# A change to a kernel

A Trainium2 kernel in raw Bass. Each change is traced through the code before it is run; then its result is given, and at the end why.

## The inputs

From the reference program:

~~~python
kernel_name = 'mk_macaron_d1_jaxref_r8_f81ab6'
~~~

The reference program's inputs, by name, type and shape:

~~~text
L0_attn_x: float32 [2, 1024, 128]
L0_attn_ln_g: float32 [2, 128]
L0_attn_ln_b: float32 [2, 128]
L0_attn_W_in: float32 [2, 256, 128]
L0_attn_b_in: float32 [2, 256]
L0_attn_W_h: float32 [2, 128, 128]
L0_attn_b_h: float32 [2, 128]
L0_attn_W_out: float32 [2, 128, 128]
L0_attn_b_out: float32 [2, 128]
L0_ffn_gate_w: float32 [8, 128]
L0_ffn_expert_gate: float32 [8, 352, 128]
L0_ffn_expert_up: float32 [8, 352, 128]
L0_ffn_expert_down: float32 [8, 128, 352]
L0_ffn_shared_gate: float32 [352, 128]
L0_ffn_shared_up: float32 [352, 128]
L0_ffn_shared_down: float32 [128, 352]
~~~

## The kernel

This version passes the check below. Parts that the changes do not touch are left out, as marked.

~~~python
from contextlib import ExitStack
import concourse.bass as bass
from concourse import mybir
F32 = mybir.dt.float32
F16 = mybir.dt.float16
U32 = mybir.dt.uint32
ALU = mybir.AluOpType
ACT = mybir.ActivationFunctionType
AX = mybir.AxisListType
P = 128
STEPS = 64
SEQS = 2
TOK = STEPS * SEQS
LAYERS = 2
EXPERTS = 8
FFNS = 1 + EXPERTS
START = (13, 24)
HALVES = 2 * STEPS
LEAD_HI, LEAD_LO = 3, 1
JOB0 = -15
SILU, MULTIPLY, DOWN = 4, dict(a=5, b=6), dict(a=8, b=9)
WEIGH, ACCUMULATE = dict(a=10, b=11), dict(a=11, b=12)
BASE_P0, BASE_P1, BASE_P2, BASE_FB, BASE_FA = 0, 27, 50, 55, 90
EPS = 1e-5
GUARD = 1e-20
X_SCALE = 16.0
W_SCALE = 64.0
UNSCALE = 1.0 / (X_SCALE * W_SCALE)
IN1 = dict(
    dve=["stats_x", "moments_x", "y", "stats_y", "moments_y", "normed"],
    pool=["eps_x", "rstd_x", "biased", "eps_y", "rstd_y", "gate", "saved"],
    pe=["turned", "projected"],
    act=["affine", "gate_tanh"])
IN2 = dict(
    dve=["y", "stats_y", "moments_y", "normed"],
    pool=["biased", "eps_y", "rstd_y", "gate"],
    pe=["read_out", "turned", "projected"],
    act=["affine", "gate_tanh"])
JOIN = dict(dve=["y", "x"], pool=[], pe=["read_out"], act=[])
FFN_IN = dict(
# ... lines 41 to 47 left out
    def __init__(self, n):
        self.static = n
    def parity(self, d):
        return (self.static + d) % 2
    def tile(self, d):
        return self.static + d
    def active(self, d, tiles):
        return 0 <= self.static + d < tiles
    def count(self, per, d, c, layer=0):
        return max(per * (self.static + d) + c, 0)
class Stage:
    def __init__(self, steps, sems):
        self.steps, self.sem = steps, sems
    def past(self, win, eng, step, d):
        steps = self.steps[eng]
        return win.count(len(steps), d, steps.index(step) + 1)
def macaron(nc, x, ln_g, ln_b, w_in, b_in, b_vh, b_h_row, w_h, w_out, b_out, gate_w, expert_gate,
            expert_up, expert_down, shared_gate, shared_up, shared_down, out):
    T = x.shape[1]
    TILES = T // STEPS
    F = shared_down.shape[0]
    CHUNKS = -(-F // P)
    CH = [min(P, F - c * P) for c in range(CHUNKS)]
    JOBS = FFNS * CHUNKS
    FIRST, LAST = -2, TILES + 2
    with ExitStack() as ctx:
        def sb(name, shape, dt=F32):
            return ctx.enter_context(nc.sbuf_tensor(name, shape, dt))
        def sem(name):
            return ctx.enter_context(nc.semaphore(name))
# ... lines 78 to 81 left out
        wi = sb("wi", [P, LAYERS, 2 * P])
        wh = sb("wh", [P, LAYERS, P])
        wo = sb("wo", [P, LAYERS, P])
# ... lines 85 to 92 left out
        ones = sb("ones", [P, TOK])
# ... lines 94 to 107 left out
        y0b = [sb(f"y0b{q}", [TOK, P]) for q in range(2)]
        y1b = [sb(f"y1b{q}", [TOK, P]) for q in range(2)]
        y0 = sb("y0", [TOK, P])
        y1 = sb("y1", [TOK, P])
        y2 = sb("y2", [TOK, P])
        hist = [[sb(f"hist{l}{q}", [P, TOK, 5]) for q in range(2)] for l in range(LAYERS)]
        gates = [[sb(f"gates{l}{q}", [P, TOK, 5]) for q in range(2)] for l in range(LAYERS)]
        u_tanh = [sb(f"u_tanh{l}", [P, TOK]) for l in range(LAYERS)]
        xn = [sb(f"xn{l}", [TOK, P]) for l in range(LAYERS)]
        xaT = [sb(f"xaT{l}", [P, TOK]) for l in range(LAYERS)]
# ... lines 118 to 127 left out
        zb = [[ctx.enter_context(nc.psum_tensor(f"zb{l}{q}", [P, 512], F32)) for q in range(2)]
              for l in range(LAYERS)]
        gu = [ctx.enter_context(nc.psum_tensor(f"gu{q}", [P, 2, 2 * TOK], F32)) for q in range(2)]
        dn = [ctx.enter_context(nc.psum_tensor(f"dn{q}", [P, 512], F32)) for q in range(2)]
        w_loaded = sem("w_loaded")
        gw_loaded = sem("gw_loaded")
        G_PARTS = [(0, 1)] + [(e, min(e + 2, FFNS)) for e in range(1, FFNS, 2)]
        D_PARTS = [(0, 1)] + [(e, min(e + 4, FFNS)) for e in range(1, FFNS, 4)]
# ... lines 136 to 138 left out
        out_stored = sem("out_stored")
        consts_dve = sem("consts_dve")
        consts_pool = sem("consts_pool")
        POOL_CONSTS = 17
        hi_made = sem("hi_made")
        lo_made = sem("lo_made")
        z_ready = [sem(f"z_ready{l}") for l in range(LAYERS)]
        c_ready = [sem(f"c_ready{l}") for l in range(LAYERS)]
        h_ready = [sem(f"h_ready{l}") for l in range(LAYERS)]
        gu_ready = sem("gu_ready")
        silu_ready = sem("silu_ready")
        hid_ready = {h: sem(f"hid_ready_{h}") for h in "ab"}
        dn_ready = sem("dn_ready")
        weighted_ready = {h: sem(f"weighted_ready_{h}") for h in "ab"}
        acc_done = {h: sem(f"acc_done_{h}") for h in "ab"}
        def stage(name, steps):
            return Stage(steps, {e: sem(f"{name}_{e}") for e, s in steps.items() if s})
        in1, in2, join = stage("in1", IN1), stage("in2", IN2), stage("join", JOIN)
        ffn_in = {h: stage(f"ffn_in_{h}", FFN_IN) for h in "ab"}
        block = ctx.enter_context(nc.Block())
        def windows(run, first=FIRST):
            for n in range(first, LAST + 1):
                run(Window(n))
        def rnn_step(win, l, slot):
            d = -l if slot >= START[l] else -1 - l
            return (d, (slot - START[l]) % STEPS) if win.active(d, TILES) else None
        begin = [JOB0 + j * HALVES // JOBS for j in range(JOBS)]
        def jobs_at(win, k, lag):
            for w in range(2):
                if k - w * HALVES - lag in begin and halves(win, w):
                    yield begin.index(k - w * HALVES - lag), w, halves(win, w)
        def splits_at(win, k, lead):
            if win.static in (-2, -1):
                for e in range(FFNS):
                    if begin[max(e * CHUNKS - lead, 0)] == k + (win.static + 1) * HALVES:
                        yield e
        def wide(win, w, e):
            n = win.static + w
            return 0 <= n <= TILES or n == TILES + 1 and e < FFNS // 2 + 1
        def halves(win, w):
            return [(h, d) for h, d in (("a", w + 1), ("b", w - 3)) if win.active(d, TILES)]
        def span(on):
            return slice(0 if on[0][0] == "a" else TOK, 2 * TOK if on[-1][0] == "b" else TOK)
        def at_step(buf, t):
            return buf[:, SEQS * t:SEQS * (t + 1), :].rearrange("p s c -> p (s c)")
        cols = {"a": slice(0, TOK), "b": slice(TOK, 2 * TOK)}
        rows = [slice(e * F + c * P, e * F + c * P + CH[c]) for e in range(FFNS) for c in range(CHUNKS)]
        @block.sync
        def _(sp):
            def window(win):
                d = 2
                if win.active(d, TILES):
                    sp.wait_ge(acc_done["a"], win.count(FFNS, 0, 1))
                    sp.wait_ge(ffn_in["a"].sem["dve"], ffn_in["a"].past(win, "dve", "normed", d - 1))
                    for s in range(SEQS):
                        t = win.tile(d)
                        src = x[s, bass.ds(t * STEPS, STEPS), :]
                        sp.dma_start(x0[win.parity(d)][s:TOK:SEQS, :], src)\
                          .then_inc(x_loaded, 16)
                d = -3
                if win.active(d, TILES):
                    sp.wait_ge(acc_done["b"], win.count(FFNS, d, FFNS))
                    sp.wait_ge(out_stored, win.count(32, d, 0))
                    for s in range(SEQS):
                        t = win.tile(d)
                        dst = out[s, bass.ds(t * STEPS, STEPS), :]
                        sp.dma_start(dst, acc_b[win.parity(d)][s:TOK:SEQS, :])\
                          .then_inc(out_stored, 16)
# ... lines 207 to 209 left out
            def load_gate_up(n):
                a, b = G_PARTS[n]
                for g, shared, routed in ((0, shared_gate, expert_gate), (1, shared_up, expert_up)):
                    src = shared if n == 0 else routed[:, (a - 1) * F:(b - 1) * F]
                    sp.dma_start(w32[g][:, a * F:b * F], src).then_inc(g_loaded[n], 16)
# ... lines 215 to 246 left out
        def _(pool):
            pool.memset(ident[:], 0.0).then_inc(consts_pool, 1)
            pool.memset(minus_half[:], -0.5).then_inc(consts_pool, 1)
            pool.memset(euler[:], 2.718281828459045).then_inc(consts_pool, 1)
            pool.iota(experts[:], pattern=[[1, EXPERTS]], base=0, channel_multiplier=0,
                      allow_small_or_imprecise_dtypes=True).then_inc(consts_pool, 1)
            pool.wait_ge(consts_pool, 4)
            pool.affine_select(out=ident[:], in_=ident[:], compare_op=ALU.not_equal, fill=1.0,
                               base=0, pattern=[[-1, P]], channel_multiplier=1)\
                .then_inc(consts_pool, 1)
            for l in range(LAYERS):
                for q in range(2):
                    pool.memset(gates[l][q][:], 0.0).then_inc(consts_pool, 1)
            for q in range(2):
                pool.memset(hidden[q][:, cols["b"]], 0.0).then_inc(consts_pool, 1)
                pool.memset(xs[q][:, :, cols["b"]], 0.0).then_inc(consts_pool, 1)
            pool.wait_ge(consts_pool, 13)
            for l in range(LAYERS):
                for q in range(2):
                    pool.memset(gates[l][q][:, :, 1], 1.0).then_inc(consts_pool, 1)
            pool.wait_ge(consts_pool, POOL_CONSTS)
            def rstd(win, stg, name, d, moments, suffix=""):
                pool.wait_ge(stg.sem["dve"], stg.past(win, "dve", moments, d))
                pool.tensor_scalar(ve[name][:], mv[name][:, 1:2], EPS, None, ALU.add).then_inc(stg.sem["pool"], 1)
                pool.wait_ge(stg.sem["pool"], stg.past(win, "pool", "eps" + suffix, d))
                pool.tensor_tensor(rs[name][:], ve[name][:], minus_half[:], ALU.pow).then_inc(stg.sem["pool"], 1)
            def gate_less_one(win, stg, l, d):
                q = win.parity(d)
                pool.wait_ge(stg.sem["act"], stg.past(win, "act", "gate_tanh", d))
                pool.tensor_scalar(gates[l][q][:, :, 2], u_tanh[l][:], 0.5, -0.5, ALU.mult, ALU.add).then_inc(stg.sem["pool"], 1)
            def route(win, h, k, base, d, q):
                stg, r = ffn_in[h], rt[h]
                if k == base + 19:
                    pool.wait_ge(stg.sem["dve"], stg.past(win, "dve", "top_logit", d))
                    pool.tensor_scalar(r["shifted"][:], r["logits"][:], r["top"][:, 0:1], None,
                                       ALU.subtract).then_inc(stg.sem["pool"], 1)
                    pool.wait_ge(stg.sem["pool"], stg.past(win, "pool", "shifted", d))
                    pool.tensor_tensor(r["exps"][:], euler[:], r["shifted"][:], ALU.pow).then_inc(stg.sem["pool"], 1)
                if k == base + 27:
                    pool.wait_ge(stg.sem["dve"], stg.past(win, "dve", "inv_total", d))
                    pool.tensor_scalar(r["probs"][:], r["exps"][:], r["inv"][:], None, ALU.mult).then_inc(stg.sem["pool"], 1)
                if k == base + 29:
                    pool.wait_ge(stg.sem["dve"], stg.past(win, "dve", "top_probs", d))
                    pool.tensor_tensor(r["pair"][:], r["ptop"][:, 0:1], r["ptop"][:, 1:2], ALU.add).then_inc(stg.sem["pool"], 1)
                    pool.wait_ge(stg.sem["pool"], stg.past(win, "pool", "pair", d))
                    pool.tensor_scalar(r["guarded"][:], r["pair"][:], GUARD, None, ALU.add).then_inc(stg.sem["pool"], 1)
                if k == base + 33:
                    pool.wait_ge(stg.sem["dve"], stg.past(win, "dve", "inv_pair", d))
                    pool.tensor_scalar(r["weights"][:], r["ptop"][:, 0:2], r["ipair"][:], 0.5,
                                       ALU.mult, ALU.mult).then_inc(stg.sem["pool"], 1)
                    pool.tensor_copy(r["index_f"][:], r["index"][:, 0:2]).then_inc(stg.sem["pool"], 1)
                    pool.wait_ge(stg.sem["pool"], stg.past(win, "pool", "index_f", d))
                    for n, name in enumerate(("first", "second")):
                        pool.tensor_scalar(r[name][:], experts[:], r["index_f"][:, n:n + 1],
                                           r["weights"][:, n:n + 1], ALU.is_equal, ALU.mult).then_inc(stg.sem["pool"], 1)
                    pool.wait_ge(stg.sem["pool"], stg.past(win, "pool", "second", d))
                    pool.tensor_tensor(comb[h][q][:], r["first"][:], r["second"][:], ALU.add).then_inc(stg.sem["pool"], 1)
# ... lines 304 to 314 left out
            def in_1(win, k, d):
                if k == BASE_P0 and win.static == 0:
                    pool.wait_ge(w_loaded, 16 * 10)
                if k == BASE_P0 + 2:
                    rstd(win, in1, "x", d, "moments_x", "_x")
                if k == BASE_P0 + 8:
                    pool.wait_ge(in1.sem["dve"], in1.past(win, "dve", "y", d))
                    pool.tensor_tensor(y0b[win.parity(d)][:], y0[:], bo[:, 0, :], ALU.add).then_inc(in1.sem["pool"], 1)
                if k == BASE_P0 + 10:
                    rstd(win, in1, "y0", d, "moments_y", "_y")
                if k == BASE_P0 + 23:
                    gate_less_one(win, in1, 0, d)
                if k == BASE_P2 + 6:
                    pool.wait_ge(join.sem["dve"], join.past(win, "dve", "x", d - 2))
                    pool.tensor_copy(x1[win.parity(d)][:], acc_a[win.parity(d)][:]).then_inc(in1.sem["pool"], 1)
            def in_2(win, k, d):
                if k == BASE_P1 + 4:
                    pool.wait_ge(in2.sem["dve"], in2.past(win, "dve", "y", d))
                    pool.tensor_tensor(y1b[win.parity(d)][:], y1[:], bo[:, 1, :], ALU.add).then_inc(in2.sem["pool"], 1)
                if k == BASE_P1 + 6:
                    rstd(win, in2, "y1", d, "moments_y", "_y")
                if k == BASE_P1 + 20:
                    gate_less_one(win, in2, 1, d)
            def window(win):
                for k in range(HALVES):
                    for h in "ab":
                        for j, w, on in jobs_at(win, k, ACCUMULATE[h]):
                            for hh, d in on:
                                if hh == h and j % CHUNKS == CHUNKS - 1:
                                    accumulate(win, h, w, d, j // CHUNKS)
                    if win.active(0, TILES):
                        in_1(win, k, 0)
                    if win.active(-1, TILES):
                        in_2(win, k, -1)
                    for h, base, d in (("b", BASE_FB, -2), ("a", BASE_FA, 2)):
                        if win.active(d, TILES):
                            if k == base + 2:
                                rstd(win, ffn_in[h], "f" + h, d, "moments")
                            route(win, h, k, base, d, win.parity(1))
            windows(window)
        @block.scalar
        def _(act):
            def split_high(e):
                for n, (a, b) in enumerate(G_PARTS):
                    if e == a:
                        act.wait_ge(g_loaded[n], 32)
                for g in range(2):
                    act.activation(w_hi[g][:, e * F:(e + 1) * F], w32[g][:, e * F:(e + 1) * F],
                                   ACT.Copy, scale=W_SCALE).then_inc(hi_made, 1)
            def drive_in(win, stg, l, k, base, d):
                q = win.parity(d)
                if k == base:
                    act.wait_ge(stg.sem["pe"], stg.past(win, "pe", "turned", d))
                    act.activation(xaT[l][:], zb[l][q][:, 3 * TOK:4 * TOK], ACT.Identity,
                                       scale=lng[:, l:l + 1], bias=lnb[:, l:l + 1]).then_inc(stg.sem["act"], 1)
                if k == base + 5:
                    act.wait_ge(stg.sem["pe"], stg.past(win, "pe", "projected", d))
                    act.activation(u_tanh[l][:], zb[l][q][:, TOK:2 * TOK], ACT.Tanh, scale=0.5,
                                       bias=half_bu[:, l:l + 1]).then_inc(stg.sem["act"], 1)
            def ffn_input(win, h, k, base, d, bank):
                stg = ffn_in[h]
                if k == base + 12:
                    act.wait_ge(stg.sem["pe"], stg.past(win, "pe", "turned", d))
                    act.activation(xs[win.parity(1)][:, 0, cols[h]], bank[:, 3 * TOK:4 * TOK],
                                       ACT.Copy, scale=X_SCALE).then_inc(stg.sem["act"], 1)
                if k == base + 13:
                    act.activation(fT[h][:], bank[:, 3 * TOK:4 * TOK], ACT.Copy).then_inc(stg.sem["act"], 1)
                if k == base + 17:
                    act.wait_ge(stg.sem["pe"], stg.past(win, "pe", "logits", d))
                    act.activation(rt[h]["logits"][:], bank[:, 2 * TOK:2 * TOK + EXPERTS],
                                       ACT.Copy).then_inc(stg.sem["act"], 1)
            def weigh(win, h, w, d, e):
                act.wait_ge(dn_ready, win.count(FFNS, w + 1, e + 1))
                if e == 1:
                    act.wait_ge(ffn_in[h].sem["pool"], ffn_in[h].past(win, "pool", "mix", d))
                act.wait_ge(acc_done[h], win.count(FFNS, d, e))
                weight = 0.5 if e == 0 else comb[h][win.parity(w)][:, e - 1:e]
                act.activation(weighted[h][:], dn[win.parity(w + e)][:, cols[h]], ACT.Copy,
                               scale=weight).then_inc(weighted_ready[h], 1)
            def window(win):
                if win.static == 0:
                    act.wait_ge(consts_dve, 4)
                for k in range(HALVES):
                    l = k % 2
                    for e in splits_at(win, k, LEAD_HI):
                        split_high(e)
                    at = rnn_step(win, l, k // 2)
                    if at:
                        d, t = at
                        act.wait_ge(z_ready[l], win.count(STEPS, d, t + 1, l))
                        z = zb[l][win.parity(d)][:, SEQS * t:SEQS * (t + 1)]
                        pd, pt = (d, t - 1) if t else (d - 1, STEPS - 1)
                        act.activation(
                            hist[l][win.parity(pd)][:, SEQS * pt:SEQS * (pt + 1), 3:5],
                            z.unsqueeze(2).to_broadcast([P, SEQS, 2]), ACT.Tanh, scale=-1.0)\
                           .then_inc(c_ready[l], 1)
                    for h in "ab":
                        for j, w, on in jobs_at(win, k, WEIGH[h]):
                            for hh, d in on:
                                if hh == h and j % CHUNKS == CHUNKS - 1:
                                    weigh(win, h, w, d, j // CHUNKS)
                    for j, w, on in jobs_at(win, k, SILU):
                        n, c = CH[j % CHUNKS], span(on)
                        act.wait_ge(gu_ready, win.count(JOBS, w + 1, j + 1))
                        act.activation(silu[win.parity(w + j)][0:n, c], gu[win.parity(w + j)][0:n, 0, c], ACT.Silu,
                                       scale=UNSCALE).then_inc(silu_ready, 1)
                    if win.active(0, TILES):
                        drive_in(win, in1, 0, k, BASE_P0 + 16, 0)
                    if win.active(-1, TILES):
                        drive_in(win, in2, 1, k, BASE_P1 + 13, -1)
                    if win.active(-2, TILES):
                        ffn_input(win, "b", k, BASE_FB, -2, zb[1][win.parity(-2)])
                    if win.active(2, TILES):
                        ffn_input(win, "a", k, BASE_FA, 2, zb[0][win.parity(1)])
            windows(window)
        @block.vector
        def _(dve):
            for l in range(LAYERS):
                dve.memset(at_step(hist[l][1], STEPS - 1), 0.0)
            dve.memset(bv_row[:], 0.0).then_inc(consts_dve, 1)
            dve.memset(ones[:], 1.0).then_inc(consts_dve, 1)
            def biases():
                dve.wait_ge(w_loaded, 16 * 10)
                dve.tensor_scalar(half_bu[:], bu[:], 0.5, None, ALU.mult).then_inc(consts_dve, 1)
                dve.tensor_tensor(bv_row[0:1, :, :], bv_row[0:1, :, :], bh_row[:], ALU.add)\
                   .then_inc(consts_dve, 1)
            def normalise(dst, src, name):
                return dve.tensor_scalar(dst[:], src[:], mv[name][:, 0:1], rs[name][:, 0:1],
                                         ALU.subtract, ALU.mult)
            def in_1(win, k, d):
                if k == BASE_P0:
                    dve.wait_ge(acc_done["a"], win.count(FFNS, d, FFNS))
                    dve.bn_stats(st["x"][:], acc_a[win.parity(d)][:]).then_inc(in1.sem["dve"], 1)
                if k == BASE_P0 + 1:
                    dve.wait_ge(in1.sem["dve"], in1.past(win, "dve", "stats_x", d))
                    dve.bn_aggr(mv["x"][:], st["x"][:]).then_inc(in1.sem["dve"], 1)
                if k == BASE_P0 + 7:
                    dve.wait_ge(in1.sem["pool"], in1.past(win, "pool", "rstd_x", d))
                    normalise(y0, acc_a[win.parity(d)], "x").then_inc(in1.sem["dve"], 1)
                if k == BASE_P0 + 8:
                    dve.wait_ge(in1.sem["dve"], in1.past(win, "dve", "y", d))
                    dve.bn_stats(st["y0"][:], y0[:]).then_inc(in1.sem["dve"], 1)
                if k == BASE_P0 + 9:
                    dve.wait_ge(in1.sem["dve"], in1.past(win, "dve", "stats_y", d))
                    dve.bn_aggr(mv["y0"][:], st["y0"][:]).then_inc(in1.sem["dve"], 1)
                if k == BASE_P0 + 13:
                    dve.wait_ge(in1.sem["pool"], in1.past(win, "pool", "rstd_y", d))
                    normalise(xn[0], y0, "y0").then_inc(in1.sem["dve"], 1)
            def in_2(win, k, d):
                if k == BASE_P1 + 3:
                    dve.wait_ge(in2.sem["pe"], in2.past(win, "pe", "read_out", d))
                    dve.wait_ge(in1.sem["pool"], in1.past(win, "pool", "biased", d))
                    dve.tensor_tensor(y1[:], zb[1][win.parity(d)][:, 2 * TOK:3 * TOK],
                                      y0b[win.parity(d)][:], ALU.add).then_inc(in2.sem["dve"], 1)
                if k == BASE_P1 + 4:
                    dve.wait_ge(in2.sem["dve"], in2.past(win, "dve", "y", d))
                    dve.bn_stats(st["y1"][:], y1[:]).then_inc(in2.sem["dve"], 1)
                if k == BASE_P1 + 5:
                    dve.wait_ge(in2.sem["dve"], in2.past(win, "dve", "stats_y", d))
                    dve.bn_aggr(mv["y1"][:], st["y1"][:]).then_inc(in2.sem["dve"], 1)
                if k == BASE_P1 + 10:
                    dve.wait_ge(in2.sem["pool"], in2.past(win, "pool", "rstd_y", d))
                    normalise(xn[1], y1, "y1").then_inc(in2.sem["dve"], 1)
            def join_x(win, k, d):
                if k == BASE_P2 + 2:
                    dve.wait_ge(join.sem["pe"], join.past(win, "pe", "read_out", d))
                    dve.wait_ge(in2.sem["pool"], in2.past(win, "pool", "biased", d))
                    dve.tensor_tensor(y2[:], zb[1][win.parity(d)][:, 2 * TOK:3 * TOK],
                                      y1b[win.parity(d)][:], ALU.add).then_inc(join.sem["dve"], 1)
                if k == BASE_P2 + 3:
                    dve.wait_ge(join.sem["dve"], join.past(win, "dve", "y", d))
                    dve.wait_ge(in1.sem["pool"], in1.past(win, "pool", "saved", d))
                    dve.tensor_tensor(x2[win.parity(d)][:], y2[:], x1[win.parity(d)][:], ALU.add).then_inc(join.sem["dve"], 1)
            def ffn_input(win, h, k, base, d):
                stg, r, name = ffn_in[h], rt[h], "f" + h
# ... lines 490 to 525 left out
            def split_low(e):
                for g in range(2):
                    dve.wait_ge(hi_made, 2 * e + g + 1)
                    part = slice(e * F, (e + 1) * F)
                    dve.scalar_tensor_tensor(out=w_lo[g][:, part], in0=w32[g][:, part],
                                             scalar=W_SCALE, in1=w_hi[g][:, part], op0=ALU.mult,
                                             op1=ALU.subtract).then_inc(lo_made, 1)
            def multiply(win, h, w, j):
                n, c = CH[j % CHUNKS], cols[h]
                if h == halves(win, w)[0][0]:
                    dve.wait_ge(silu_ready, win.count(JOBS, w + 1, j + 1))
                dve.scalar_tensor_tensor(out=hidden[win.parity(w + j)][0:n, c], in0=gu[win.parity(w + j)][0:n, 1, c],
                                         scalar=UNSCALE, in1=silu[win.parity(w + j)][0:n, c], op0=ALU.mult,
                                         op1=ALU.mult).then_inc(hid_ready[h], 1)
            def window(win):
                for k in range(HALVES):
                    l = k % 2
                    for e in splits_at(win, k, LEAD_LO):
                        split_low(e)
                    if win.static == -1 and k == HALVES - 20:
                        biases()
                    at = rnn_step(win, l, k // 2)
                    if at:
                        d, t = at
                        q = win.parity(d)
                        pd, pt = (d, t - 1) if t else (d - 1, STEPS - 1)
                        dve.wait_ge(c_ready[l], win.count(STEPS, d, t + 1, l))
                        if t == 0:
                            dve.wait_ge((in1, in2)[l].sem["pool"], (in1, in2)[l].past(win, "pool", "gate", d))
                        dve.tensor_tensor_scan(
                            out=at_step(hist[l][q], t)[:, 0:8],
                            data0=at_step(gates[l][q], t)[:, 0:8],
                            data1=at_step(hist[l][win.parity(pd)], pt)[:, 2:10],
                            initial=0.0, op0=ALU.mult, op1=ALU.subtract).then_inc(h_ready[l], 1)
                    for h in "ab":
                        for j, w, on in jobs_at(win, k, MULTIPLY[h]):
                            for hh, d in on:
                                if hh == h:
                                    multiply(win, h, w, j)
                    if win.active(0, TILES):
                        in_1(win, k, 0)
                    if win.active(-1, TILES):
                        in_2(win, k, -1)
                    if win.active(-2, TILES):
                        join_x(win, k, -2)
                        ffn_input(win, "b", k, BASE_FB, -2)
                    if win.active(2, TILES):
                        ffn_input(win, "a", k, BASE_FA, 2)
            windows(window)
        @block.tensor
        def _(pe):
            pe.wait_ge(consts_pool, 5)
            def project(win, stg, l, k, base, d):
# ... lines 579 to 591 left out
                if k == base + 5:
                    pe.matmul(bank[:, TOK:2 * TOK], wi[:, l, 0:P], xaT[l][:], start=False, stop=True,
                                  skip_group_check=True).then_inc(stg.sem["pe"], 1)
            def read_out(win, stg, l, k, base, d):
                if k == base:
                    q = win.parity(d)
                    if l == 0:
                        pe.wait_ge(ffn_in["b"].sem["act"], ffn_in["b"].past(win, "act", "logits_copied", d - 2))
                    pe.wait_ge(h_ready[l], win.count(STEPS, d, STEPS, l))
                    pe.matmul(zb[1][q][:, 2 * TOK:3 * TOK], hist[l][q][:, :, 2], wo[:, l, :], start=True, stop=True,
                                  skip_group_check=True).then_inc(stg.sem["pe"], 1)
            def ffn_input(win, h, k, base, d, bank):
                stg = ffn_in[h]
                if k == base + 10:
                    pe.wait_ge(stg.sem["dve"], stg.past(win, "dve", "normed", d))
                    pe.transpose(bank[:, 3 * TOK:4 * TOK], fn[h][:], ident[:]).then_inc(stg.sem["pe"], 1)
                if k == base + 15:
                    pe.wait_ge(stg.sem["act"], stg.past(win, "act", "full", d))
                    if win.static == FIRST:
                        pe.wait_ge(gw_loaded, 16)
                    pe.matmul(bank[:, 2 * TOK:2 * TOK + EXPERTS], fT[h][:], gw[:], start=True,
                                  stop=True, skip_group_check=True).then_inc(stg.sem["pe"], 1)
            def last_of(win, w, early):
                pairs = (("a", w + 1), ("b", w - 3))
                return [(h, d) for h, d in pairs
                        if win.active(d, TILES) or (early and win.static + d == TILES)]
            def gate_or_up(win, on, w, j, g, passes):
                e, ch = divmod(j, CHUNKS)
                n, q = CH[ch], win.parity(w + j)
                c = slice(0, 2 * TOK) if wide(win, w, e) else span(on)
                src = xs[win.parity(w)]
                if g == 0 and 0 in passes:
                    for h, d in last_of(win, w, j < 2):
                        pe.wait_ge(hid_ready[h], win.count(JOBS, d, j - 1))
                    if j == 0:
                        for h, d in on:
                            pe.wait_ge(ffn_in[h].sem["dve"], ffn_in[h].past(win, "dve", "low", d))
                if win.static + w == -1 and 0 in passes:
                    pe.wait_ge(lo_made, 2 * e + 2)
                dst = gu[q][0:n, g, c]
                r = rows[j]
                products = ((w_hi, 0), (w_hi, 1), (w_lo, 0), (w_lo, 1))
                last = 2
                passes = [p for p in passes if p <= last]
                for p in passes:
                    part, low = products[p]
                    mm = pe.matmul(dst, part[g][:, r], src[:, low, c], start=(g == 0 and p == 0),
                                   stop=(p == last), skip_group_check=True)
                if g == 1 and last in passes:
                    mm.then_inc(gu_ready, 1)
            def down(win, on, w, j, h):
# ... lines 643 to 659 left out
                if ch == CHUNKS - 1 and h == last:
                    mm.then_inc(dn_ready, 1)
            def window(win):
                for k in range(HALVES):
                    l = k % 2
                    if win.static == -1 and k == HALVES - 20:
                        pe.wait_ge(w_loaded, 16 * 10)
                        pe.wait_ge(consts_dve, 4)
                        pe.wait_ge(consts_pool, POOL_CONSTS)
                    at = rnn_step(win, l, k // 2)
                    if at:
                        d, t = at
                        pd, pt = (d, t - 1) if t else (d - 1, STEPS - 1)
                        if t == 0:
                            pe.wait_ge((in1, in2)[l].sem["act"], (in1, in2)[l].past(win, "act", "gate_tanh", d))
                        pe.wait_ge(h_ready[l], win.count(STEPS, d, t, l))
                        z = zb[l][win.parity(d)][:, SEQS * t:SEQS * (t + 1)]
                        pe.matmul(z, wh[:, l, :], hist[l][win.parity(pd)][:, SEQS * pt:SEQS * (pt + 1), 2], start=False,
                                  stop=True, skip_group_check=True).then_inc(z_ready[l], 1)
                    for lag, g, passes in ((0, 0, (0,)), (1, 0, (1, 2, 3)), (2, 1, (0, 1)), (3, 1, (2,))):
                        for j, w, on in jobs_at(win, k, lag):
                            gate_or_up(win, on, w, j, g, passes)
                    for h in "ab":
                        for j, w, on in jobs_at(win, k, DOWN[h]):
                            down(win, on, w, j, h)
                    if win.active(0, TILES):
                        project(win, in1, 0, k, BASE_P0 + 15, 0)
                    if win.active(-1, TILES):
                        read_out(win, in2, 0, k, BASE_P1, -1)
                        project(win, in2, 1, k, BASE_P1 + 12, -1)
                    if win.active(-2, TILES):
                        read_out(win, join, 1, k, BASE_P2, -2)
                        ffn_input(win, "b", k, BASE_FB, -2, zb[1][win.parity(-2)])
                    if win.active(2, TILES):
                        ffn_input(win, "a", k, BASE_FA, 2, zb[0][win.parity(1)])
            windows(window)
def kernel(**inputs):
# ... lines 697 to 701 left out
    D = b_in.shape[1] // 2
    def turned(w):
        return w.transpose(2, 0, 1).reshape(w.shape[2], -1)
# ... lines 705 to 718 left out
    for name, v in arrays.items():
        maps[name] = np.ascontiguousarray(v)
        args.append(nc.dram_tensor(name, v.shape, mybir.dt.from_np(v.dtype), kind="ExternalInput").ap())
    args.append(nc.dram_tensor("out", a["L0_attn_x"].shape, F32, kind="ExternalOutput").ap())
# ... lines 723 to 726 left out
~~~

## The check

Each version is built for the chip and then run in the instruction-level simulator with its race detector on. The run must end, and the outputs must be finite and agree with the reference within bounds. A version can fail by a data race, a semaphore race, a deadlock, NaN or inf, wrong values, a read of memory that it has not written, or a refusal by the build. The simulator fills memory that was never written with NaN and refuses most reads of bytes that still belong to an earlier tile.

## Change 1, to the kernel above

~~~diff
--- before.py
+++ after.py
@@ -14,25 +14,35 @@
 LAYERS = 2
 EXPERTS = 8
 FFNS = 1 + EXPERTS
-START = (13, 24)
+START = (15, 28)
 HALVES = 2 * STEPS
 LEAD_HI, LEAD_LO = 3, 1
 JOB0 = -15
 SILU, MULTIPLY, DOWN = 4, dict(a=5, b=6), dict(a=8, b=9)
 WEIGH, ACCUMULATE = dict(a=10, b=11), dict(a=11, b=12)
-BASE_P0, BASE_P1, BASE_P2, BASE_FB, BASE_FA = 0, 27, 50, 55, 90
+BASE_P0, BASE_P1, BASE_P2, BASE_FB, BASE_FA = 0, 31, 58, 63, 90
 EPS = 1e-5
 GUARD = 1e-20
 X_SCALE = 16.0
 W_SCALE = 64.0
 UNSCALE = 1.0 / (X_SCALE * W_SCALE)
+H_SCALE = 16384.0
+H_GRID = H_SCALE / 2048
+ROUND = 1.5 * 2 ** 23 * H_GRID
+SLOTS = 10
+HI, LO = 4, 8
+Z_SCALE = H_SCALE * W_SCALE
+GATE_FLOOR = -1.0 + 2.0 ** -24
+PIECES = 4
 IN1 = dict(
-    dve=["stats_x", "moments_x", "y", "stats_y", "moments_y", "normed"],
+    dve=["stats_x", "moments_x", "y", "stats_y", "moments_y", "normed", "gate", "gate_h",
+         "inverse0", "inverse1", "inverse2", "inverse3"],
     pool=["eps_x", "rstd_x", "biased", "eps_y", "rstd_y", "gate", "saved"],
     pe=["turned", "projected"],
     act=["affine", "gate_tanh"])
 IN2 = dict(
-    dve=["y", "stats_y", "moments_y", "normed"],
+    dve=["y", "stats_y", "moments_y", "normed", "gate", "gate_h",
+         "inverse0", "inverse1", "inverse2", "inverse3"],
     pool=["biased", "eps_y", "rstd_y", "gate"],
     pe=["read_out", "turned", "projected"],
     act=["affine", "gate_tanh"])
@@ -110,8 +120,12 @@
         y0 = sb("y0", [TOK, P])
         y1 = sb("y1", [TOK, P])
         y2 = sb("y2", [TOK, P])
-        hist = [[sb(f"hist{l}{q}", [P, TOK, 5]) for q in range(2)] for l in range(LAYERS)]
-        gates = [[sb(f"gates{l}{q}", [P, TOK, 5]) for q in range(2)] for l in range(LAYERS)]
+        hist = [[sb(f"hist{l}{q}", [P, TOK, SLOTS], F16) for q in range(2)] for l in range(LAYERS)]
+        coef = [[sb(f"coef{l}{q}", [P, TOK, SLOTS]) for q in range(2)] for l in range(LAYERS)]
+        feed = [[sb(f"feed{l}{q}", [P, SEQS, SLOTS]) for q in range(2)] for l in range(LAYERS)]
+        wh16 = [sb(f"wh16_{n}", [P, LAYERS, P], F16) for n in ("hi", "lo")]
+        wo16 = [sb(f"wo16_{n}", [P, LAYERS, P], F16) for n in ("hi", "lo")]
+        gate2 = [sb(f"gate2_{l}", [P, TOK]) for l in range(LAYERS)]
         u_tanh = [sb(f"u_tanh{l}", [P, TOK]) for l in range(LAYERS)]
         xn = [sb(f"xn{l}", [TOK, P]) for l in range(LAYERS)]
         xaT = [sb(f"xaT{l}", [P, TOK]) for l in range(LAYERS)]
@@ -139,12 +153,15 @@
         out_stored = sem("out_stored")
         consts_dve = sem("consts_dve")
         consts_pool = sem("consts_pool")
-        POOL_CONSTS = 17
+        rnn_hi = sem("rnn_hi")
+        POOL_CONSTS = 17 + 4 * 7
+        DVE_CONSTS = 7
         hi_made = sem("hi_made")
         lo_made = sem("lo_made")
         z_ready = [sem(f"z_ready{l}") for l in range(LAYERS)]
         c_ready = [sem(f"c_ready{l}") for l in range(LAYERS)]
         h_ready = [sem(f"h_ready{l}") for l in range(LAYERS)]
+        fed = [sem(f"fed{l}") for l in range(LAYERS)]
         gu_ready = sem("gu_ready")
         silu_ready = sem("silu_ready")
         hid_ready = {h: sem(f"hid_ready_{h}") for h in "ab"}
@@ -180,7 +197,11 @@
         def span(on):
             return slice(0 if on[0][0] == "a" else TOK, 2 * TOK if on[-1][0] == "b" else TOK)
         def at_step(buf, t):
-            return buf[:, SEQS * t:SEQS * (t + 1), :].rearrange("p s c -> p (s c)")
+            return buf[:, SEQS * t:SEQS * (t + 1), :].rearrange("p s c -> p (s c)")[:, 0:SEQS * SLOTS - 1]
+        def feed_slots(l, t):
+            return feed[l][t % 2][:].rearrange("p s (a b) -> p s a b", a=2)
+        def state(l, q, t, slot):
+            return hist[l][q][:, SEQS * t:SEQS * (t + 1), slot]
         cols = {"a": slice(0, TOK), "b": slice(TOK, 2 * TOK)}
         rows = [slice(e * F + c * P, e * F + c * P + CH[c]) for e in range(FFNS) for c in range(CHUNKS)]
         @block.sync
@@ -254,26 +275,32 @@
             pool.affine_select(out=ident[:], in_=ident[:], compare_op=ALU.not_equal, fill=1.0,
                                base=0, pattern=[[-1, P]], channel_multiplier=1)\
                 .then_inc(consts_pool, 1)
-            for l in range(LAYERS):
-                for q in range(2):
-                    pool.memset(gates[l][q][:], 0.0).then_inc(consts_pool, 1)
             for q in range(2):
                 pool.memset(hidden[q][:, cols["b"]], 0.0).then_inc(consts_pool, 1)
                 pool.memset(xs[q][:, :, cols["b"]], 0.0).then_inc(consts_pool, 1)
-            pool.wait_ge(consts_pool, 13)
+            pool.wait_ge(consts_pool, 9)
             for l in range(LAYERS):
                 for q in range(2):
-                    pool.memset(gates[l][q][:, :, 1], 1.0).then_inc(consts_pool, 1)
+                    pool.memset(coef[l][q][:], 0.0).then_inc(consts_pool, 1)
+                    pool.memset(feed[l][q][:], 0.0).then_inc(consts_pool, 1)
+            pool.wait_ge(consts_pool, 17)
+            for l in range(LAYERS):
+                for q in range(2):
+                    for slot, value in ((1, -1.0 / H_SCALE), (3, 1.0), (4, 1.0), (5, -1.0),
+                                        (7, -H_SCALE)):
+                        pool.memset(coef[l][q][:, :, slot], value).then_inc(consts_pool, 1)
+                    for slot, value in ((3, ROUND), (4, -ROUND)):
+                        pool.memset(feed[l][q][:, :, slot], value).then_inc(consts_pool, 1)
             pool.wait_ge(consts_pool, POOL_CONSTS)
             def rstd(win, stg, name, d, moments, suffix=""):
                 pool.wait_ge(stg.sem["dve"], stg.past(win, "dve", moments, d))
                 pool.tensor_scalar(ve[name][:], mv[name][:, 1:2], EPS, None, ALU.add).then_inc(stg.sem["pool"], 1)
                 pool.wait_ge(stg.sem["pool"], stg.past(win, "pool", "eps" + suffix, d))
                 pool.tensor_tensor(rs[name][:], ve[name][:], minus_half[:], ALU.pow).then_inc(stg.sem["pool"], 1)
-            def gate_less_one(win, stg, l, d):
+            def minus_gate(win, stg, l, d):
                 q = win.parity(d)
-                pool.wait_ge(stg.sem["act"], stg.past(win, "act", "gate_tanh", d))
-                pool.tensor_scalar(gates[l][q][:, :, 2], u_tanh[l][:], 0.5, -0.5, ALU.mult, ALU.add).then_inc(stg.sem["pool"], 1)
+                pool.wait_ge(stg.sem["dve"], stg.past(win, "dve", "gate", d))
+                pool.tensor_scalar(coef[l][q][:, :, 8], gate2[l][:], -0.5, None, ALU.mult).then_inc(stg.sem["pool"], 1)
             def route(win, h, k, base, d, q):
                 stg, r = ffn_in[h], rt[h]
                 if k == base + 19:
@@ -323,7 +350,7 @@
                 if k == BASE_P0 + 10:
                     rstd(win, in1, "y0", d, "moments_y", "_y")
                 if k == BASE_P0 + 23:
-                    gate_less_one(win, in1, 0, d)
+                    minus_gate(win, in1, 0, d)
                 if k == BASE_P2 + 6:
                     pool.wait_ge(join.sem["dve"], join.past(win, "dve", "x", d - 2))
                     pool.tensor_copy(x1[win.parity(d)][:], acc_a[win.parity(d)][:]).then_inc(in1.sem["pool"], 1)
@@ -334,7 +361,7 @@
                 if k == BASE_P1 + 6:
                     rstd(win, in2, "y1", d, "moments_y", "_y")
                 if k == BASE_P1 + 20:
-                    gate_less_one(win, in2, 1, d)
+                    minus_gate(win, in2, 1, d)
             def window(win):
                 for k in range(HALVES):
                     for h in "ab":
@@ -361,6 +388,10 @@
                 for g in range(2):
                     act.activation(w_hi[g][:, e * F:(e + 1) * F], w32[g][:, e * F:(e + 1) * F],
                                    ACT.Copy, scale=W_SCALE).then_inc(hi_made, 1)
+            def recurrent_high():
+                act.wait_ge(w_loaded, 16 * 10)
+                act.activation(wh16[0][:], wh[:], ACT.Copy, scale=W_SCALE).then_inc(rnn_hi, 1)
+                act.activation(wo16[0][:], wo[:], ACT.Copy, scale=W_SCALE).then_inc(rnn_hi, 1)
             def drive_in(win, stg, l, k, base, d):
                 q = win.parity(d)
                 if k == base:
@@ -393,21 +424,21 @@
                                scale=weight).then_inc(weighted_ready[h], 1)
             def window(win):
                 if win.static == 0:
-                    act.wait_ge(consts_dve, 4)
+                    act.wait_ge(consts_dve, DVE_CONSTS)
                 for k in range(HALVES):
                     l = k % 2
                     for e in splits_at(win, k, LEAD_HI):
                         split_high(e)
+                    if win.static == -1 and k == HALVES - 20:
+                        recurrent_high()
                     at = rnn_step(win, l, k // 2)
                     if at:
                         d, t = at
                         act.wait_ge(z_ready[l], win.count(STEPS, d, t + 1, l))
                         z = zb[l][win.parity(d)][:, SEQS * t:SEQS * (t + 1)]
-                        pd, pt = (d, t - 1) if t else (d - 1, STEPS - 1)
-                        act.activation(
-                            hist[l][win.parity(pd)][:, SEQS * pt:SEQS * (pt + 1), 3:5],
-                            z.unsqueeze(2).to_broadcast([P, SEQS, 2]), ACT.Tanh, scale=-1.0)\
-                           .then_inc(c_ready[l], 1)
+                        act.activation(feed_slots(l, t)[:, :, :, 1],
+                                       z.unsqueeze(2).to_broadcast([P, SEQS, 2]), ACT.Tanh,
+                                       scale=1.0 / Z_SCALE).then_inc(c_ready[l], 1)
                     for h in "ab":
                         for j, w, on in jobs_at(win, k, WEIGH[h]):
                             for hh, d in on:
@@ -430,17 +461,38 @@
         @block.vector
         def _(dve):
             for l in range(LAYERS):
-                dve.memset(at_step(hist[l][1], STEPS - 1), 0.0)
+                dve.memset(hist[l][1][:, SEQS * (STEPS - 1):SEQS * STEPS, :], 0.0)
             dve.memset(bv_row[:], 0.0).then_inc(consts_dve, 1)
-            dve.memset(ones[:], 1.0).then_inc(consts_dve, 1)
+            dve.memset(ones[:], Z_SCALE).then_inc(consts_dve, 1)
             def biases():
                 dve.wait_ge(w_loaded, 16 * 10)
                 dve.tensor_scalar(half_bu[:], bu[:], 0.5, None, ALU.mult).then_inc(consts_dve, 1)
                 dve.tensor_tensor(bv_row[0:1, :, :], bv_row[0:1, :, :], bh_row[:], ALU.add)\
                    .then_inc(consts_dve, 1)
+                dve.tensor_scalar(wi[:, :, P:2 * P], wi[:, :, P:2 * P], Z_SCALE, None, ALU.mult)\
+                   .then_inc(consts_dve, 1)
+                for n, (whole, half) in enumerate(((wh, wh16), (wo, wo16))):
+                    dve.wait_ge(rnn_hi, n + 1)
+                    dve.scalar_tensor_tensor(out=half[1][:], in0=whole[:], scalar=W_SCALE, in1=half[0][:],
+                                             op0=ALU.mult, op1=ALU.subtract).then_inc(consts_dve, 1)
             def normalise(dst, src, name):
                 return dve.tensor_scalar(dst[:], src[:], mv[name][:, 0:1], rs[name][:, 0:1],
                                          ALU.subtract, ALU.mult)
+            def gate(win, stg, l, k, base, d):
+                q = win.parity(d)
+                if k == base:
+                    dve.wait_ge(stg.sem["act"], stg.past(win, "act", "gate_tanh", d))
+                    dve.tensor_scalar(gate2[l][:], u_tanh[l][:], GATE_FLOOR, 1.0, ALU.max, ALU.add)\
+                       .then_inc(stg.sem["dve"], 1)
+                if k == base + 1:
+                    dve.wait_ge(stg.sem["dve"], stg.past(win, "dve", "gate", d))
+                    dve.tensor_scalar(coef[l][q][:, :, 2], gate2[l][:], H_SCALE / 2, None, ALU.mult)\
+                       .then_inc(stg.sem["dve"], 1)
+                for n in range(PIECES):
+                    if k == base + 2 + 2 * n:
+                        part = slice(n * TOK // PIECES, (n + 1) * TOK // PIECES)
+                        dve.wait_ge(stg.sem["dve"], stg.past(win, "dve", "gate_h", d))
+                        dve.reciprocal(coef[l][q][:, part, 6], coef[l][q][:, part, 2]).then_inc(stg.sem["dve"], 1)
             def in_1(win, k, d):
                 if k == BASE_P0:
                     dve.wait_ge(acc_done["a"], win.count(FFNS, d, FFNS))
@@ -460,12 +512,14 @@
                 if k == BASE_P0 + 13:
                     dve.wait_ge(in1.sem["pool"], in1.past(win, "pool", "rstd_y", d))
                     normalise(xn[0], y0, "y0").then_inc(in1.sem["dve"], 1)
+                gate(win, in1, 0, k, BASE_P0 + 22, d)
             def in_2(win, k, d):
                 if k == BASE_P1 + 3:
                     dve.wait_ge(in2.sem["pe"], in2.past(win, "pe", "read_out", d))
                     dve.wait_ge(in1.sem["pool"], in1.past(win, "pool", "biased", d))
-                    dve.tensor_tensor(y1[:], zb[1][win.parity(d)][:, 2 * TOK:3 * TOK],
-                                      y0b[win.parity(d)][:], ALU.add).then_inc(in2.sem["dve"], 1)
+                    dve.scalar_tensor_tensor(out=y1[:], in0=zb[1][win.parity(d)][:, 2 * TOK:3 * TOK],
+                                             scalar=1.0 / Z_SCALE, in1=y0b[win.parity(d)][:],
+                                             op0=ALU.mult, op1=ALU.add).then_inc(in2.sem["dve"], 1)
                 if k == BASE_P1 + 4:
                     dve.wait_ge(in2.sem["dve"], in2.past(win, "dve", "y", d))
                     dve.bn_stats(st["y1"][:], y1[:]).then_inc(in2.sem["dve"], 1)
@@ -475,12 +529,14 @@
                 if k == BASE_P1 + 10:
                     dve.wait_ge(in2.sem["pool"], in2.past(win, "pool", "rstd_y", d))
                     normalise(xn[1], y1, "y1").then_inc(in2.sem["dve"], 1)
+                gate(win, in2, 1, k, BASE_P1 + 19, d)
             def join_x(win, k, d):
                 if k == BASE_P2 + 2:
                     dve.wait_ge(join.sem["pe"], join.past(win, "pe", "read_out", d))
                     dve.wait_ge(in2.sem["pool"], in2.past(win, "pool", "biased", d))
-                    dve.tensor_tensor(y2[:], zb[1][win.parity(d)][:, 2 * TOK:3 * TOK],
-                                      y1b[win.parity(d)][:], ALU.add).then_inc(join.sem["dve"], 1)
+                    dve.scalar_tensor_tensor(out=y2[:], in0=zb[1][win.parity(d)][:, 2 * TOK:3 * TOK],
+                                             scalar=1.0 / Z_SCALE, in1=y1b[win.parity(d)][:],
+                                             op0=ALU.mult, op1=ALU.add).then_inc(join.sem["dve"], 1)
                 if k == BASE_P2 + 3:
                     dve.wait_ge(join.sem["dve"], join.past(win, "dve", "y", d))
                     dve.wait_ge(in1.sem["pool"], in1.past(win, "pool", "saved", d))
@@ -548,20 +604,30 @@
                     if at:
                         d, t = at
                         q = win.parity(d)
-                        pd, pt = (d, t - 1) if t else (d - 1, STEPS - 1)
-                        dve.wait_ge(c_ready[l], win.count(STEPS, d, t + 1, l))
                         if t == 0:
                             dve.wait_ge((in1, in2)[l].sem["pool"], (in1, in2)[l].past(win, "pool", "gate", d))
+                        if t % (STEPS // PIECES) == 0:
+                            piece = f"inverse{t // (STEPS // PIECES)}"
+                            dve.wait_ge((in1, in2)[l].sem["dve"], (in1, in2)[l].past(win, "dve", piece, d))
+                        if t or d + win.static:
+                            dve.wait_ge(fed[l], win.count(STEPS, d, t, l))
+                        dve.wait_ge(c_ready[l], win.count(STEPS, d, t + 1, l))
                         dve.tensor_tensor_scan(
-                            out=at_step(hist[l][q], t)[:, 0:8],
-                            data0=at_step(gates[l][q], t)[:, 0:8],
-                            data1=at_step(hist[l][win.parity(pd)], pt)[:, 2:10],
-                            initial=0.0, op0=ALU.mult, op1=ALU.subtract).then_inc(h_ready[l], 1)
+                            out=at_step(hist[l][q], t), data0=at_step(coef[l][q], t),
+                            data1=feed[l][t % 2][:].rearrange("p s c -> p (s c)")[:, 0:SEQS * SLOTS - 1],
+                            initial=0.0, op0=ALU.mult, op1=ALU.add).then_inc(h_ready[l], 1)
                     for h in "ab":
                         for j, w, on in jobs_at(win, k, MULTIPLY[h]):
                             for hh, d in on:
                                 if hh == h:
                                     multiply(win, h, w, j)
+                    if at:
+                        dve.wait_ge(h_ready[l], win.count(STEPS, d, t + 1, l))
+                        dve.tensor_tensor(
+                            feed_slots(l, t + 1)[:, :, :, 0:3:2],
+                            state(l, q, t, HI).unsqueeze(2).unsqueeze(3).to_broadcast([P, SEQS, 2, 2]),
+                            state(l, q, t, LO).unsqueeze(2).unsqueeze(3).to_broadcast([P, SEQS, 2, 2]),
+                            ALU.add).then_inc(fed[l], 1)
                     if win.active(0, TILES):
                         in_1(win, k, 0)
                     if win.active(-1, TILES):
@@ -598,8 +664,10 @@
                     if l == 0:
                         pe.wait_ge(ffn_in["b"].sem["act"], ffn_in["b"].past(win, "act", "logits_copied", d - 2))
                     pe.wait_ge(h_ready[l], win.count(STEPS, d, STEPS, l))
-                    pe.matmul(zb[1][q][:, 2 * TOK:3 * TOK], hist[l][q][:, :, 2], wo[:, l, :], start=True, stop=True,
-                                  skip_group_check=True).then_inc(stg.sem["pe"], 1)
+                    for n, (slot, w) in enumerate(((HI, 0), (HI, 1), (LO, 0))):
+                        mm = pe.matmul(zb[1][q][:, 2 * TOK:3 * TOK], hist[l][q][:, :, slot], wo16[w][:, l, :],
+                                       start=(n == 0), stop=(n == 2), skip_group_check=True)
+                    mm.then_inc(stg.sem["pe"], 1)
             def ffn_input(win, h, k, base, d, bank):
                 stg = ffn_in[h]
                 if k == base + 10:
@@ -664,7 +732,7 @@
                     l = k % 2
                     if win.static == -1 and k == HALVES - 20:
                         pe.wait_ge(w_loaded, 16 * 10)
-                        pe.wait_ge(consts_dve, 4)
+                        pe.wait_ge(consts_dve, DVE_CONSTS)
                         pe.wait_ge(consts_pool, POOL_CONSTS)
                     at = rnn_step(win, l, k // 2)
                     if at:
@@ -674,8 +742,10 @@
                             pe.wait_ge((in1, in2)[l].sem["act"], (in1, in2)[l].past(win, "act", "gate_tanh", d))
                         pe.wait_ge(h_ready[l], win.count(STEPS, d, t, l))
                         z = zb[l][win.parity(d)][:, SEQS * t:SEQS * (t + 1)]
-                        pe.matmul(z, wh[:, l, :], hist[l][win.parity(pd)][:, SEQS * pt:SEQS * (pt + 1), 2], start=False,
-                                  stop=True, skip_group_check=True).then_inc(z_ready[l], 1)
+                        for n, (slot, w) in enumerate(((HI, 0), (HI, 1), (LO, 0))):
+                            mm = pe.matmul(z, wh16[w][:, l, :], state(l, win.parity(pd), pt, slot), start=False,
+                                           stop=(n == 2), skip_group_check=True)
+                        mm.then_inc(z_ready[l], 1)
                     for lag, g, passes in ((0, 0, (0,)), (1, 0, (1, 2, 3)), (2, 1, (0, 1)), (3, 1, (2,))):
                         for j, w, on in jobs_at(win, k, lag):
                             gate_or_up(win, on, w, j, g, passes)
~~~

### Trace

1. Hunks in order.
   - Constants: START (15, 28), BASE_P1 31, BASE_P2 58, BASE_FB 63, new scales, and DVE step lists of 12 and 10.
   - Buffers: `hist` becomes F16 with 10 slots, `coef` replaces `gates`, and `feed`, `wh16`, `wo16`, `gate2` are new.
   - Semaphores: `rnn_hi` and `fed` are new. POOL_CONSTS is 45 and DVE_CONSTS is 7.
   - Views: `at_step` covers 19 elements. `feed_slots` and `state` are new.
   - Pool: constants and `minus_gate`. ACT: `recurrent_high`, and tanh into `feed`.
   - DVE: `biases`, `gate`, scaled `y1`/`y2`, a new scan, and a feed add.
   - PE: three fp16 products for read-out and for each recurrent step.

2. Scan algebra, with H = 16384, h' = H·h_old and gate g. The `coef` slots are 0, -1/H, Hg, 1, 1, -1, 1/(Hg), -H, -g, 0. The `feed` slots are h', c, h', ROUND, -ROUND, h', c, h', 0, 0.
   - s0 = h', s1 = c-h, s2 = h'+Hg(c-h), which is the new state N.
   - s3 = N+ROUND, and s4 is N rounded to the grid of 8 (hi).
   - s5 = h'-hi, s6 = s5/(Hg)+c, s7 = h'-Hc-s5/g.
   - s8 = -g·s7 = (h'-hi)+gHc-gh' = N-hi, which is lo.
   - HI = 4 and LO = 8 match. s9 has coefficient 0, and slot 0 of the second sequence restarts with coefficient 0. The 19 elements end at slot 8 of that sequence.

3. F16 range. hi reaches 16384 in steps of 8, which is 2048 grid units, so 11 bits hold it. |lo| is about 4 at most. Slot 3 is ROUND = 1.5·2^23·8, about 1.0e8, beyond the F16 maximum of 65504, so the byte stored there may become inf. Does anything read it? `state(..., HI)`, `state(..., LO)` and the read-out's `hist[l][q][:, :, slot]` take slots 4 and 8 only. The scan carries its state inside the engine, whose compute is FP32 by the Trainium skill's VectorE page, so s4 is formed from fp32 s3. An inf in an unread slot therefore spreads nowhere. The Trainium skill does not say whether the conversion saturates, so this stays a risk if stored values themselves are screened.

4. Zero gate: `GATE_FLOOR` makes `gate2` at least 2^-24, so slot 2 is at least 8192·2^-24 = 2^-11 and the reciprocal is at most 2048. No division by zero follows. s7 could pass F16 range only for very small g, and that slot is unread too.

5. Pool constants: four, then `affine_select` gives 5, four memsets give 9, eight give 17, and 4·7 gives 45. Each wait equals the full count at its point, and the whole-buffer memsets precede the slot memsets by a wait.

6. DVE constants: `bv_row`, `ones`, `half_bu`, the bias add, `wi` and two lo halves make 7. ACT issues `recurrent_high` at window -1, k = 108, after `w_loaded`. DVE waits `rnn_hi` 1 and 2 at the same k. Can this cycle? ACT's two copies need only the loads, and ACT work up to k = 107 needs only loads and earlier PE, DVE and Pool jobs. PE waits `consts_dve` 7 before its first recurrent step and hence before using `wh16`, `wo16` and the scaled `wi`.

7. Stage counts. in1 DVE increments come at k = 0, 1, 7, 8, 9, 13, 22, 23, 24, 26, 28, 30, in list order. in2's come at 34, 35, 36, 41, 50, 51, 52, 54, 56, 58. Layer 0 starts at slot 15, k = 30; its `inverse0` was issued at 24. Layer 1 starts at slot 28, k = 57; its `inverse0` was issued at 52. Later pieces are needed at t = 16, 32 and 48, 32 or more k after the start. Pool's gate is issued at k = 23 and 51. Every wait names something issued earlier.

8. `feed` by hand. At t = 0 of tile 0 the `fed` wait is skipped and `feed[l][0]` holds Pool's zeros; the Pool gate wait orders that. ACT's tanh follows PE, which waited POOL_CONSTS. After scan 0, DVE waits `h_ready` 1 and writes slots 0, 2, 5, 7 of `feed[l][1]`. At t = 1, `fed` 1 is required. At t = 63, slots of `feed[l][0]` are written for the next tile's t = 0, whose wait is 64. Does ACT at t overwrite a buffer still being read? Its last reader is scan t-2, and `z_ready` for t follows `h_ready` t. ACT and the DVE add may overlap in time, yet slots 1, 6 and 0, 2, 5, 7 are disjoint bytes.

9. `gate2` and `u_tanh` reuse. DVE rewrites `gate2` one window later, after it waited on Pool's gate at t = 0. ACT rewrites `u_tanh` after projected, which follows affine, turned and normed, issued by DVE after its wait on the previous gate. Pool's write to `coef` slot 8 waits for DVE's gate, issued after DVE waited `h_ready` of all tile n-2 scans.

10. `hist` reuse. Layer 0's tile n-2 was read out one window earlier and DVE's `y` waited on it. Layer 1's tile m-2 was closed by `join`. Tile n-1 ends for layer 0 at slot 14, k = 28, before `read_out` at 31. Layer 1 ends at slot 27, k = 55, before 58. The initial memset now fills all slots of both sequences of the last step.

11. PE operands: both sides are F16, the stationary width is 128, and the strided views stay inside each partition. Recurrent products use `start=False` onto the v projection, which uses `wi` scaled by Z_SCALE and `ones` set to Z_SCALE; tanh divides by Z_SCALE. The projection's opening lines are left out. Read-out starts a group with its first product, and `y1`/`y2` multiply by 1/Z_SCALE with one PSUM input each.

12. Later stages: "b" at 63 gives route work to k = 96, and its jobs begin near k = 113. `saved` at 64 follows join's x at 61. SBUF grows by roughly 14 KB per partition; the total cannot be formed.

13. Weighing: counts, ordering and algebra close. The riskiest new access is the F16 scan output's slot 3, closed for values by the `HI, LO = 4, 8` readers. If stored infinities are rejected anywhere, that fails first as an inf on the way. A pass is the more likely forecast.

Verdict before the run: it passes the check (chance of passing: 62 in 100).

### Result

The version deadlocked.

~~~text
DeadlockException: Deadlock detected!
simulate(): machine quiescent with 53 timeline(s) still parked — deadlock:
  core 0 I-22371: parked on SemWait { wait: SyncWait { sync_type: semaphore, id: 121, ant_name: Some("h_ready0"), wait_mode: sem_ge_imm, wait_value: Some(3), wait_reg: None }, receive_overhead_ns: 29 }
  core 0 I-2239
~~~

## Trying a fix

The message names one waiter, for "h_ready0" to reach 3, and is cut in the next entry. At window 0 the tensor queue asks for 3 before layer 0's t = 3, so two scans had finished and the third never ran. The scans run in the vector queue. There "d, t = at" is followed by the multiply loops, whose "for hh, d in on" rebinds "d" before the new feed add uses it. In window 0, "on" holds a "d" of 1 for w = 0. With CHUNKS likely 2, job 6 begins at k = 27 and multiplies at k = 32, where t = 1. The add then waits for 64·1 + 1 + 1 = 66 instead of 2, ahead of every scan that could raise it. The added count after the loops sets this off. A repair must keep the recurrence's "d"; renaming the unused loop variable does so. The other printed queues use their "d" before such loops.

~~~diff
--- before.py
+++ after.py
@@ -619,5 +619,5 @@
                     for h in "ab":
                         for j, w, on in jobs_at(win, k, MULTIPLY[h]):
-                            for hh, d in on:
+                            for hh, _ in on:
                                 if hh == h:
                                     multiply(win, h, w, j)
~~~

The feed add now waits for the scan just issued in its own queue, whatever jobs fall on that k, so the chain from scan to add to next scan closes. It also removes waits that a negative "d" from half b would have made too small. No count or buffer changes. The stopped run never tested the later tiles or the fp16 split values, so a hidden second fault remains possible, though a pass is likelier. Chance of passing: 77 in 100.

The patched version passed the check.

The run confirms that the rebound `d` caused the deadlock and that the rename cures it; the patched version was not run on a chip. It adds no wait and gives up nothing of the change. "With CHUNKS likely 2, job 6" guesses at a value that is not printed and needs no guess: job 3·`CHUNKS` begins at -15 + 42 = 27 for any `CHUNKS`. `d` of 1 needs more than one tile.

## Why change 1 failed

Python loop targets outlive the loop and belong to the whole function body. After `for hh, d in on:` has run, `d` is the tile offset of the last FFN half, no longer the one that `rnn_step` gave, and `win.count` turns it into a count for another tile. Before the change the vector queue used the recurrence's `d` only ahead of that loop, and the next k unpacked it afresh.

On a chip the wait can never be met either: the debugging page of the Trainium skill lists an unsatisfiable set of semaphore waits as a cause of hangs.

The trace in hindsight. Step 8 went wrong. It says "After scan 0, DVE waits `h_ready` 1 and writes slots 0, 2, 5, 7", assuming that `d` still held the value from `at`. At t = 0, k = 30, that held in this run, since scan 1 was reached. For `CHUNKS` of 1, 2 or 3 no multiply job falls at k = 30; the value of `CHUNKS` is not printed. The next trip, t = 1 at k = 32, was checked only for its `fed` value; its `h_ready` wait was never computed.

The lines between the scan and the new add, `for j, w, on in jobs_at(win, k, MULTIPLY[h]):` and `for hh, d in on:`, stand in the diff as context, and no step visited them.

Step 13's "counts, ordering and algebra close" is false for this count. Step 3's worry about slot 3 is not a fault under this check: the patched version keeps that slot, and it passed.

To carry over. When a change adds a use of a name such as `d` further down a Python body, check every rebinding of it, `for` targets included, between its binding and the new use. Where the name goes into a wait, compute the semaphore value on a trip where those loops really run.
